# A change to a kernel

A Trainium2 kernel in Tile for eight cores. Each change is traced through the code before it is run; then its result is given, and at the end why.

## The inputs

From the reference program:

~~~python
kernel_name = 'mk_adj_preln_d4_adj_r2_d4028e'
~~~

The reference program's inputs, by name, type and shape, before any split over the cores:

~~~text
x: bfloat16 [3327, 256]
adj: bfloat16 [3327, 3327]
L0_gnn_W: bfloat16 [256, 256]
L0_gnn_a: bfloat16 [512, 1]
L0_gnn_wtrans: bfloat16 [512, 256]
L1_gnn_W: bfloat16 [256, 256]
L1_gnn_b: bfloat16 [256]
L2_gnn_weight: bfloat16 [256, 256]
L3_gnn_t: bfloat16 [1]
L3_gnn_weight: bfloat16 [256, 256]
~~~

## The kernel

This version passes the check below.

~~~python
from contextlib import ExitStack
from concourse import bass, mybir
from concourse.masks import make_identity
ALU = mybir.AluOpType
ACT = mybir.ActivationFunctionType
AX = mybir.AxisListType
BF = mybir.dt.bfloat16
F32 = mybir.dt.float32
I32 = mybir.dt.int32
N = 3327
D = 256
OWN = 416
NT = 4
SZ = [112, 112, 96, 96]
OFF = [0, 112, 224, 320]
KN = [7, 7, 6, 6]
K0 = [0, 7, 14, 20]
NK = 26
TAIL = 6
SH = 2
RING = 6
PW = 416 + SH
EPS = 1e-5
GROUPS = [list(range(8))]
def input_shard_spec():
    return {}
def kernel(tc, ins, outs):
    nc = tc.nc
    x, adj, out = ins["x"], ins["adj"], outs[0]
    with (
        tc.sbuf_pool(name="sb", bufs=1) as sb,
        tc.sbuf_pool(name="wk", bufs=2) as wk,
        tc.psum_pool(name="ps", bufs=1) as ps,
    ):
        def acc_tile(t, shape, dt, nm):
            return ps.tile(shape, dt, name=nm, tag=f"acc{t}")
        def z_tile(shape, dt, nm):
            return ps.tile(shape, dt, name=nm, tag="z", bufs=2)
        def m_tile(shape, dt, nm):
            return ps.tile(shape, dt, name=nm, tag="m", bufs=2)
        def load_rows(eng, pid, dst, src, f, t):
            body = bass.AP(src, 0, [[NK * f, 128], [f, NK - 1], [1, f]])
            kn = KN[t] - (t == 3)
            rows = body[bass.ds(pid * 16, 16), K0[t]:K0[t] + kn, :].rearrange("p a f -> a p f")
            eng.dma_start(out=dst[0:16 * kn, t, 0:f], in_=rows)
            if t == 3:
                tail = bass.AP(src, (NK - 1) * f, [[NK * f, 127], [1, f]])
                last = (pid * OWN + (OWN - 1)) % N
                eng.dma_start(out=dst[80:95, t, 0:f], in_=tail[bass.ds(pid * 16, 15), :])
                eng.dma_start(out=dst[95:96, t, 0:f], in_=src[bass.ds(last, 1), :])
        front = ExitStack()
        front.enter_context(tc.manual_schedule())
        W0 = sb.tile([128, 2, D], BF, name="W0")
        abc = sb.tile([128, 2, D], BF, name="abc")
        xin = sb.tile([128, NT, D], BF, name="xin")
        A = sb.tile([128, NT, 3328], BF, name="A")
        idf = sb.tile([128, 128], F32, name="idf")
        idb = sb.tile([128, 128], BF, name="idb")
        epst = sb.tile([128, 1], F32, name="epst")
        m1t = sb.tile([128, 1], F32, name="m1t")
        onesA = sb.tile([128, 32], BF, name="onesA")
        U2B = sb.tile([128, NK, 32], BF, name="U2B")
        sel = sb.tile([128, 2], F32, name="sel")
        mv = sb.tile([128, NT, 2], F32, name="mv")
        wh1 = sb.tile([128, NT], F32, name="wh1")
        T = sb.tile([128, NK, OWN], BF, name="T")
        PM = sb.tile([128, 2 * NK + RING, PW], BF, name="PM")
        MP, MM = PM[:, 0:NK], PM[:, NK:2 * NK]
        PX = sb.tile([128, NK + RING, OWN], BF, name="PX")
        rxA = sb.tile([128, NK, D + 2], BF, name="rxA")
        rxB = sb.tile([128, NK, D], BF, name="rxB")
        hM = sb.tile([128, NK, D], BF, name="hM")
        warm = hM[:, 0:2, :].rearrange("p k f -> p (k f)")
        nc.vector.memset(warm, 0.0)
        nc.gpsimd.memset(A[:, :, N:N + 1], 0.0)
        nc.scalar.dma_start(out=W0[:], in_=ins["L0_gnn_W"][:, :].rearrange("(b p) f -> p b f", p=128))
        nc.scalar.dma_start(out=abc[:], in_=ins["L0_gnn_a"][:, :].rearrange("(w f) o -> (o w) f", w=2).partition_broadcast(128))
        pid_s = nc.sync.partition_id()
        pid_a = nc.scalar.partition_id()
        pid_g = nc.gpsimd.partition_id()
        load_rows(nc.sync, pid_s, A, adj, N, 0)
        load_rows(nc.scalar, pid_a, xin, x, D, 1)
        load_rows(nc.sync, pid_s, xin, x, D, 0)
        load_rows(nc.sync, pid_s, xin, x, D, 2)
        load_rows(nc.gpsimd, pid_g, xin, x, D, 3)
        for t in range(1, NT):
            load_rows(nc.sync, pid_s, A, adj, N, t)
        nc.scalar.preload_act_table_set("natural_log_exp_and_others")
        def keep_warm(n):
            w = z_tile([128, 512], F32, "warmup")
            for _ in range(n):
                nc.tensor.matmul(w[:], lhsT=warm[:, 0:128], rhs=warm, start=True, stop=True)
        keep_warm(8)
        make_identity(nc, idf[:])
        nc.vector.memset(epst[:], EPS)
        nc.vector.memset(m1t[:], -1.0)
        nc.vector.memset(onesA[:], 0.0)
        nc.vector.memset(onesA[:, 0:1], 1.0)
        nc.vector.memset(mv[:], 1.0)
        nc.gpsimd.memset(wh1[:], 0.0)
        nc.gpsimd.memset(U2B[:], 0.0)
        nc.gpsimd.memset(MP[:, :, 0:1], 1.0)
        nc.gpsimd.memset(MP[:, :, 1:2], 0.0)
        nc.gpsimd.affine_select(out=MP[:, NK - 1, 0:1], in_=MP[:, NK - 1, 0:1], compare_op=ALU.is_ge, fill=0.0, base=126, pattern=[[0, 1]], channel_multiplier=-1)
        class Exchange:
            def __init__(self, dst, w):
                self.dst, self.w = dst, w
                self.es = ExitStack()
                self.cc = self.es.enter_context(tc.collective(replica_groups=GROUPS, shared_outs=[dst[:]], sems=NT))
                self.inc = [0] * NT
            def view(self, t):
                return self.dst[:, K0[t]:K0[t] + KN[t], 0:self.w]
            def send(self, t, src):
                self.inc[t] = self.cc.remote_dma_broadcast_einops(
                    self.view(t), src[:SZ[t], 0:self.w], remote_sem=self.cc.sems[t],
                    repeat="R (a p) f -> S (R p) a f", sizes={"p": 16})
            def finish(self):
                for t in range(NT):
                    self.cc.wait_inc(self.cc.sems[t], self.inc[t], acquire=[self.view(t)])
                self.es.close()
        def cols(t):
            return slice(SH + OFF[t], SH + OFF[t] + SZ[t])
        trs = {}
        def transposes(t, tj, tag):
            s = SZ[t]
            At = A[:s, t, :].rearrange("i (P k) -> i k P", k=NK)
            alloc = {"z": z_tile, "m": m_tile}.get(tag) or (lambda *a: acc_tile(tag, *a))
            pt = alloc([128, KN[tj], s], BF, f"tr{t}_{tj}")
            for a in range(KN[tj]):
                nc.tensor.matmul(pt[:, a, :], lhsT=At[:, K0[tj] + a, :], rhs=idb[:s, :s], is_transpose=True, start=True, stop=True)
            trs[t, tj] = pt
        def evac(t, tj, act=False):
            dst = T[:, K0[tj]:K0[tj] + KN[tj], OFF[t]:OFF[t] + SZ[t]]
            if act:
                nc.scalar.copy(dst, trs[t, tj][:])
            else:
                nc.vector.tensor_copy(dst, trs[t, tj][:])
        def mask(t, tj, eng=None):
            ks = slice(K0[tj], K0[tj] + KN[tj])
            (eng or nc.vector).tensor_scalar(out=MP[:, ks, cols(t)], in0=T[:, ks, OFF[t]:OFF[t] + SZ[t]], scalar1=0.0, scalar2=None, op0=ALU.is_gt)
        def strip_sum(pd, c, first, final, ones, src):
            nc.tensor.matmul(pd[32 * c:32 * c + 32, :], lhsT=ones, rhs=src, start=first, stop=final, tile_position=(0, 32 * c), skip_group_check=True)
        def stat(t):
            st = wk.tile([128, 6], F32, name="st")
            nc.vector.bn_stats(out=st[:SZ[t]], in_=xin[:SZ[t], t, :])
            nc.vector.bn_aggr(out=mv[:SZ[t], t, :], in_=st[:SZ[t]])
        lnv = sb.tile([128, NT], F32, name="lnv")
        rstd = sb.tile([128, NT], F32, name="rstd")
        nmr = sb.tile([128, NT], F32, name="nmr")
        mine0 = sb.tile([128, NT, D + 2], BF, name="mine0")
        own2 = sb.tile([128, NT], F32, name="own2")
        wab = sb.tile([128, 2, D], F32, name="wab")
        def inv_std(p):
            nc.scalar.activation(out=lnv[:, p], in_=mv[:, p, 1], func=ACT.Ln, bias=epst[:])
            nc.scalar.activation(out=rstd[:, p], in_=lnv[:, p], func=ACT.Exp, scale=-0.5)
        def shift(p):
            nc.vector.scalar_tensor_tensor(out=nmr[:, p], in0=mv[:, p, 0], scalar=-1.0, in1=rstd[:, p], op0=ALU.mult, op1=ALU.mult)
        def h0(t):
            s = SZ[t]
            nc.scalar.activation(out=mine0[:s, t, 0:D], in_=xin[:s, t, :], func=ACT.Relu, scale=rstd[:s, t:t + 1], bias=nmr[:s, t:t + 1])
        def dot(t, w, out):
            s = SZ[t]
            junk = wk.tile([128, D], F32, name="junk")
            nc.vector.tensor_tensor_reduce(out=junk[:s], in0=mine0[:s, t, 0:D], in1=wab[:s, w, :], scale=1.0, scalar=0.0, op0=ALU.mult, op1=ALU.add, accum_out=out[:s, t:t + 1])
        def split(p, s):
            hi, lo = mine0[:s, p, D], mine0[:s, p, D + 1]
            nc.vector.tensor_copy(hi, own2[:s, p])
            nc.vector.tensor_tensor(out=lo, in0=own2[:s, p], in1=hi, op=ALU.subtract)
        LO, HI = slice(0, 2), slice(2, 4)
        ex = Exchange(rxA, D + 2)
        wac = sb.tile([128, 2, 2], F32, name="wac")
        for b in range(2):
            for w in range(2):
                junk = wk.tile([128, D], F32, name="junk")
                nc.vector.tensor_tensor_reduce(out=junk[:], in0=W0[:, b, :], in1=abc[:, w, :], scale=1.0, scalar=0.0, op0=ALU.mult, op1=ALU.add, accum_out=wac[:, b, w:w + 1])
        nc.vector.tensor_copy(idb[:], idf[:])
        for w in range(2):
            pw = m_tile([128, D], F32, "pw")
            for b in range(2):
                nc.tensor.matmul(pw[:, b * 128:(b + 1) * 128], lhsT=wac[:, b, w:w + 1].to_broadcast([128, 128]), rhs=idf[:], start=True, stop=True)
            nc.scalar.copy(wab[:, w, :], pw[:])
        wacb = sb.tile([128, 2, 2], BF, name="wacb")
        nc.vector.tensor_copy(wacb[:], wac[:])
        for tj in range(4):
            transposes(0, tj, tj)
        def norms():
            for w in range(2):
                for b in range(2):
                    wcol = wacb[:, b, w:w + 1]
                    nc.tensor.matmul(pn[:, w:w + 1], lhsT=wcol.to_broadcast([128, 128]), rhs=wcol, start=(w == 0 and b == 0), stop=(b == 1), skip_group_check=True)
        pn = m_tile([128, 2], F32, "pn")
        nrm = sb.tile([128, 2], F32, name="nrm")
        lim = sb.tile([128, 1], F32, name="lim")
        fast = sb.tile([128, 1], F32, name="fast")
        sc = sb.tile([128, 1], F32, name="sc")
        fl = sb.tile([1, 1], I32, name="fl")
        xr = sb.tile([128, NT, D], F32, name="xr")
        norms()
        evac(0, 0, True)
        stat(0), stat(1)
        inv_std(LO)
        stat(2)
        shift(LO)
        h0(0), h0(1)
        stat(3)
        inv_std(HI)
        transposes(1, 0, "z")
        transposes(1, 1, "z")
        transposes(1, 2, 0)
        dot(0, 1, own2)
        shift(HI)
        h0(2), h0(3)
        dot(1, 1, own2)
        split(LO, 112)
        mask(0, 0, nc.gpsimd)
        ex.send(0, mine0[:, 0])
        ex.send(1, mine0[:, 1])
        for tj in range(1, 4):
            evac(0, tj, True)
        transposes(1, 3, 1)
        dot(2, 1, own2)
        nc.vector.tensor_copy(nrm[:], pn[:])
        dot(3, 1, own2)
        split(HI, 96)
        ex.send(2, mine0[:, 2])
        ex.send(3, mine0[:, 3])
        nc.vector.scalar_tensor_tensor(out=lim[:], in0=nrm[:, 0:1], scalar=0.64, in1=nrm[:, 1:2], op0=ALU.mult, op1=ALU.add)
        dot(0, 0, wh1)
        nc.vector.tensor_scalar(out=fast[:], in0=lim[:], scalar1=9.4, scalar2=None, op0=ALU.is_le)
        dot(1, 0, wh1)
        nc.vector.tensor_scalar(out=fl[:], in0=fast[0:1], scalar1=0.5, scalar2=None, op0=ALU.is_lt)
        nc.gpsimd.tensor_scalar(out=sc[:], in0=fast[:], scalar1=-0.2, scalar2=None, op0=ALU.mult)
        mask(0, 1, nc.gpsimd)
        dot(2, 0, wh1)
        dot(3, 0, wh1)
        transposes(2, 0, 2)
        transposes(2, 1, 3)
        evac(1, 0)
        evac(1, 2, True), evac(1, 3, True)
        ex.finish()
        w1bc = sb.tile([128, OWN], F32, name="w1bc")
        rho = sb.tile([128, OWN], BF, name="rho")
        pb = m_tile([128, OWN], F32, "pb")
        for t in range(NT):
            s = SZ[t]
            nc.tensor.matmul(pb[:, OFF[t]:OFF[t] + s], lhsT=wh1[:s, t:t + 1].to_broadcast([s, 128]), rhs=idf[:s, :s], start=True, stop=True)
        evac(1, 1)
        mask(1, 0)
        mask(0, 2, nc.gpsimd)
        evac(2, 1, True)
        evac(2, 0)
        transposes(3, 0, "m")
        flag = nc.values_load(fl[0:1, 0:1], min_val=0, max_val=1)
        nc.scalar.copy(w1bc[:], pb[:])
        mask(2, 0)
        transposes(3, 1, "z")
        transposes(2, 2, "z")
        evac(3, 0)
        nc.scalar.activation(out=rho[:], in_=w1bc[:], func=ACT.Exp, scale=0.8)
        nc.vector.tensor_reduce(out=sel[:], in_=idf[:].rearrange("p (c m) -> p m c", m=32)[:, 0:2, :], axis=AX.X, op=ALU.add)
        mask(3, 0)
        Wt = sb.tile([128, 4, D], BF, name="Wt")
        front.close()
        with tc.If(flag > 0):
            Ef = rxB[:].rearrange("p k f -> p (k f)").bitcast(F32)
            Xf = hM[:].rearrange("p k f -> p (k f)").bitcast(F32)
            X = Xf.rearrange("p (P k) -> p P k", k=NK)
            E3 = Ef.rearrange("p (k P) -> p k P", k=NK)
            wh2s = sb.tile([128, NK], F32, name="wh2s")
            ext = sb.tile([128, 2, NT], F32, name="ext")
            top = sb.tile([128, 2, NT], F32, name="top")
            nc.vector.tensor_tensor(out=wh2s[:], in0=rxA[:, :, D], in1=rxA[:, :, D + 1], op=ALU.add)
            nc.vector.tensor_tensor(out=E3, in0=idf[:].unsqueeze(1).to_broadcast([128, NK, 128]), in1=wh2s[:].unsqueeze(2).to_broadcast([128, NK, 128]), op=ALU.mult)
            for k in range(0, NK, 4):
                n = min(4, NK - k)
                pz = z_tile([128, 4, 128], F32, "pz")
                nc.tensor.matmul(pz[:, 0:n, :].rearrange("p k P -> p (k P)"), lhsT=m1t[:].to_broadcast([128, 128]), rhs=Ef[:, 128 * k:128 * (k + n)], start=True, stop=True)
                nc.scalar.activation(out=X[:, :, k:k + n].rearrange("p P k -> p k P"), in_=pz[:, 0:n, :], func=ACT.Copy, scale=-1.0)
            nc.vector.memset(ext[:], 0.0)
            for t in range(NT):
                s = SZ[t]
                for w in range(2):
                    nc.vector.tensor_scalar(out=Ef[:s], in0=A[:s, t, :], scalar1=0.0, scalar2=1.0, op0=ALU.is_gt, op1=ALU.subtract)
                    nc.vector.scalar_tensor_tensor(out=Ef[:s], in0=Ef[:s], scalar=1e30, in1=Xf[:s], op0=ALU.mult, op1=(ALU.add, ALU.subtract)[w])
                    nc.vector.tensor_reduce(out=ext[:s, w, t:t + 1], in_=Ef[:s], axis=AX.X, op=ALU.max)
            for w in range(2):
                nc.vector.tensor_tensor(out=ext[:, w], in0=wh1[:], in1=ext[:, w], op=(ALU.add, ALU.subtract)[w])
                nc.vector.scalar_tensor_tensor(out=top[:, w], in0=ext[:, w], scalar=0.2, in1=ext[:, w], op0=ALU.mult, op1=ALU.max)
            pts = []
            for w in range(2):
                pt = z_tile([128, OWN], F32, "pt")
                for t in range(NT):
                    s = SZ[t]
                    nc.tensor.matmul(pt[:, OFF[t]:OFF[t] + s], lhsT=top[:s, w, t:t + 1].to_broadcast([s, 128]), rhs=idf[:s, :s], start=True, stop=True)
                pts.append(pt)
            for k in range(0, NK, 8):
                n = min(8, NK - k)
                full = [128, n, OWN]
                Eg = Ef[:, 0:n * OWN].rearrange("p (k i) -> p k i", i=OWN)
                Xg = Xf[:, 0:n * OWN].rearrange("p (k i) -> p k i", i=OWN)
                nc.vector.tensor_tensor(out=Eg, in0=w1bc[:].unsqueeze(1).to_broadcast(full), in1=wh2s[:, k:k + n].unsqueeze(2).to_broadcast(full), op=ALU.add)
                nc.vector.scalar_tensor_tensor(out=Eg, in0=Eg, scalar=0.2, in1=Eg, op0=ALU.mult, op1=ALU.max)
                for w, dst in ((0, PX[:, k:k + n, :]), (1, MM[:, k:k + n, SH:])):
                    nc.vector.tensor_tensor(out=Xg, in0=Eg, in1=pts[w][:].unsqueeze(1).to_broadcast(full), op=ALU.subtract)
                    nc.vector.tensor_scalar(out=Xg, in0=Xg, scalar1=(1.0, -1.0)[w], scalar2=0.0, op0=ALU.mult, op1=ALU.min)
                    nc.scalar.activation(out=dst, in_=Xg, func=ACT.Exp)
        body0 = ExitStack()
        body0.enter_context(tc.manual_schedule())
        nc.sync.dma_start(out=Wt[:], in_=ins["L0_gnn_wtrans"][:, :].rearrange("(b p) f -> p b f", p=128))
        W1 = sb.tile([128, 2, D], BF, name="W1")
        nc.sync.dma_start(out=W1[:], in_=ins["L1_gnn_W"][:, :].rearrange("(b p) f -> p b f", p=128))
        W2r = sb.tile([128, 2, D], BF, name="W2r")
        nc.sync.dma_start(out=W2r[:], in_=ins["L2_gnn_weight"][:, :].rearrange("(b p) f -> p b f", p=128))
        W3 = sb.tile([128, 2, D], BF, name="W3")
        nc.sync.dma_start(out=W3[:], in_=ins["L3_gnn_weight"][:, :].rearrange("(b p) f -> p b f", p=128))
        b1 = sb.tile([128, D], BF, name="b1")
        nc.sync.dma_start(out=b1[:], in_=ins["L1_gnn_b"][:].unsqueeze(0).partition_broadcast(128))
        tsb = sb.tile([128, 1], BF, name="tsb")
        nc.sync.dma_start(out=tsb[:], in_=ins["L3_gnn_t"][:].unsqueeze(0).partition_broadcast(128))
        def spread(nm, pd):
            ds = wk.tile([128, OWN], F32, name="ds")
            nc.vector.tensor_copy(ds[:, 0:224], pd[:, 0:224])
            nc.scalar.copy(ds[:, 224:OWN], pd[:, 224:OWN])
            return ds
        def to_columns(nm, ds):
            pr = m_tile([128, NT, 2], F32, "pr" + nm)
            for t in range(NT):
                nc.tensor.matmul(pr[:SZ[t], t, :], lhsT=ds[:, OFF[t]:OFF[t] + SZ[t]], rhs=sel[:], start=True, stop=True)
            return pr
        def collect(nm, pr, res):
            nc.vector.tensor_copy(res[:112, 0:2, :], pr[:112, 0:2, :])
            nc.vector.tensor_copy(res[:96, 2:4, :], pr[:96, 2:4, :])
        rs = sb.tile([128, NT, 2], F32, name="rs")
        dsum = sb.tile([128, NT, 2], F32, name="dsum")
        lnd = sb.tile([128, NT], F32, name="lnd")
        neg = sb.tile([128, NT], F32, name="neg")
        dis = sb.tile([128, NT], F32, name="dis")
        rec = sb.tile([128, NT, 2], F32, name="rec")
        emp = sb.tile([128, NT], F32, name="emp")
        sg2 = sb.tile([128, 2, D], BF, name="sg2")
        Wd = sb.tile([128, 2, D], BF, name="Wd")
        ts = sb.tile([128, 1], F32, name="ts")
        omt = sb.tile([128, 1], F32, name="omt")
        cb = sb.tile([128, D], BF, name="cb")
        nc.gpsimd.memset(rs[:], 1.0)
        nc.gpsimd.memset(dsum[:], 1.0)
        accs = [acc_tile(t, [128, 4, SZ[t] + (SH if t == 0 else 0)], F32, f"y{t}") for t in range(NT)]
        Y0 = [SH, 0, 0, 0]
        def att(k, t):
            s = SZ[t]
            for sg, P, h in ((0, MP, rxA), (1, MM, hM)):
                lo = 0 if (t == 0 and sg == 0) else Y0[t]
                for b in range(2):
                    nc.tensor.matmul(accs[t][:, 2 * sg + b, lo:Y0[t] + s], lhsT=h[:, k, b * 128:(b + 1) * 128], rhs=P[:, k, SH + OFF[t] - Y0[t] + lo:SH + OFF[t] + s], start=(k == 0 and b == 0 and sg == 0), stop=(k == NK - 1), skip_group_check=True)
        wh2 = sb.tile([128, NK], F32, name="wh2")
        nw2 = sb.tile([128, NK], F32, name="nw2")
        v1 = sb.tile([128, NK], F32, name="v1")
        v2 = sb.tile([128, NK], F32, name="v2")
        u2 = sb.tile([128, NK], F32, name="u2")
        def factors(ks):
            nc.vector.tensor_tensor(out=wh2[:, ks], in0=rxA[:, ks, D], in1=rxA[:, ks, D + 1], op=ALU.add)
            nc.scalar.activation(out=U2B[:, ks, 1], in_=wh2[:, ks], func=ACT.Exp, scale=sc[:])
            nc.scalar.activation(out=v1[:, ks], in_=wh2[:, ks], func=ACT.Exp)
            nc.scalar.activation(out=v2[:, ks], in_=wh2[:, ks], func=ACT.Exp, scale=0.2)
            nc.vector.tensor_scalar(out=nw2[:, ks], in0=wh2[:, ks], scalar1=-0.8, scalar2=None, op0=ALU.mult)
            nc.vector.tensor_copy(u2[:, ks], U2B[:, ks, 1])
        def scores(k0):
            for d in range(2):
                k = k0 + d
                nc.scalar.activation(out=PM[:, 2 * NK + k % RING, SH:], in_=w1bc[:], func=ACT.Exp, scale=-0.8, bias=nw2[:, k:k + 1])
                if k % 3 == 2 and k > 6:
                    nc.scalar.activation(out=hM[:, k, :], in_=rxA[:, k, 0:D], func=ACT.Copy, scale=u2[:, k:k + 1])
                else:
                    nc.gpsimd.tensor_scalar(out=hM[:, k, :], in0=rxA[:, k, 0:D], scalar1=u2[:, k:k + 1], scalar2=None, op0=ALU.mult)
        def positive(k):
            nc.vector.tensor_scalar(out=PX[:, NK + k % RING, :], in0=rho[:], scalar1=v1[:, k:k + 1], scalar2=v2[:, k:k + 1], op0=ALU.mult, op1=ALU.max)
        def row_sums(k0):
            for d in range(2):
                strip_sum(pdd, d, k0 == 0, k0 + 2 == NK, onesA[:], MP[:, k0 + d, SH:])
            for d in range(2):
                strip_sum(pdd, 2 + d, k0 == 0, k0 + 2 == NK, U2B[:, k0 + d, :], MM[:, k0 + d, SH:])
        def degrees(ks):
            for k in ks:
                strip_sum(pdr, k % 4, k < 4, k >= NK - 4, onesA[:], T[:, k, :])
        factors(slice(0, 7))
        transposes(3, 2, "m")
        scores(0)
        positive(0), positive(1)
        mask(1, 1)
        evac(3, 1, True)
        transposes(2, 3, "z")
        late = {0: ((2, 1), (3, 1)), 6: ((1, 2),), 8: ((2, 2), (3, 2)), 10: ((0, 3),), 12: ((1, 3),), 14: ((2, 3), (3, 3))}
        back = {0: (2, 2), 2: (3, 2), 4: (2, 3), 6: (3, 3)}
        for k0 in range(0, NK, 2):
            kk, slot = slice(k0, k0 + 2), k0 % RING
            if k0 + 2 < NK:
                scores(k0 + 2)
                positive(k0 + 2), positive(k0 + 3)
            nc.vector.tensor_tensor(out=MM[:, kk, SH:], in0=PM[:, bass.ds(flag * (k0 - NK - slot) + (2 * NK + slot), 2), SH:], in1=MP[:, kk, SH:], op=ALU.min)
            nc.vector.tensor_tensor(out=MP[:, kk, SH:], in0=PX[:, bass.ds(flag * (k0 - NK - slot) + (NK + slot), 2), :], in1=MP[:, kk, SH:], op=ALU.mult)
            for t, tj in late.get(k0, ()):
                mask(t, tj)
            if k0 in back:
                evac(*back[k0], True)
            if k0 < NK - TAIL:
                for k in (k0, k0 + 1):
                    for t in range(NT):
                        att(k, t)
            if k0 == 0:
                factors(slice(7, NK))
                transposes(3, 3, "z")
                pdd = m_tile([128, OWN], F32, "pdd")
            if k0 < NK - TAIL:
                row_sums(k0)
            if k0 == 8:
                pdr = m_tile([128, OWN], F32, "pdr")
            if k0 in (8, 10, 12, 14):
                degrees(range((k0 - 8) * 13 // 4, (k0 - 6) * 13 // 4))
            if k0 == 16:
                nc.scalar.mul(Wt[:, 2:4, :], Wt[:, 2:4, :], -1.0)
                nc.vector.tensor_tensor(out=Wd[:], in0=Wt[:, 0:2, :], in1=Wt[:, 2:4, :], op=ALU.add)
            if k0 == 18:
                nc.scalar.activation(out=sg2[:], in_=W2r[:], func=ACT.Sign)
            if k0 == 22:
                dsr = spread("r", pdr)
        nc.gpsimd.tensor_copy(ts[:], tsb[:])
        nc.gpsimd.tensor_scalar(out=omt[:], in0=ts[:], scalar1=-1.0, scalar2=1.0, op0=ALU.mult, op1=ALU.add)
        def stats(t):
            s = SZ[t]
            st = wk.tile([128, 6], F32, name="st")
            nc.vector.bn_stats(out=st[:s], in_=xr[:s, t, :])
            m2 = wk.tile([128, 2], F32, name="m2", bufs=4)
            nc.vector.bn_aggr(out=m2[:s], in_=st[:s])
            return m2
        def norm_relu(t, m2, bias, dst):
            s = SZ[t]
            lv = wk.tile([128, 3], F32, name="lv")
            nc.scalar.activation(out=lv[:s, 0:1], in_=m2[:s, 1:2], func=ACT.Ln, bias=epst[:s])
            kw = {} if bias is None else {"bias": bias}
            nc.scalar.activation(out=lv[:s, 1:2], in_=lv[:s, 0:1], func=ACT.Exp, scale=-0.5, **kw)
            nc.vector.tensor_scalar(out=lv[:s, 2:3], in0=m2[:s, 0:1], scalar1=lv[:s, 1:2], scalar2=-1.0, op0=ALU.mult, op1=ALU.mult)
            nc.scalar.activation(out=dst, in_=xr[:s, t, :], func=ACT.Relu, scale=lv[:s, 1:2], bias=lv[:s, 2:3])
        def outgoing(nm):
            return wk.tile([128, D], BF, name=nm, tag="mine", bufs=8)
        zs, yts, m2s = {}, {}, {}
        def tail0(t, ks):
            for k in ks:
                att(k, t)
        def take0(t):
            s, y0 = SZ[t], Y0[t]
            yt = wk.tile([128, 4, 112], BF, name="yt")
            nc.scalar.copy(yt[:, 2:4, :s], accs[t][:, 2:4, y0:y0 + s])
            nc.vector.tensor_copy(yt[:, 0:2, :s], accs[t][:, 0:2, y0:y0 + s])
            yts[t] = yt
        def mean_row():
            hm = wk.tile([128, 2], BF, name="hm")
            nc.vector.tensor_scalar(out=hm[:], in0=accs[0][:, 0:2, 0], scalar1=1.0 / N, scalar2=None, op0=ALU.mult)
            pc = m_tile([128, D], F32, "pc")
            for b in range(2):
                nc.tensor.matmul(pc[:], lhsT=hm[:, b:b + 1].to_broadcast([128, 128]), rhs=Wd[:, b, :], start=(b == 0), stop=(b == 1))
            nc.scalar.copy(cb[:], pc[:])
        def project0(t):
            s, yt = SZ[t], yts[t]
            z = z_tile([128, 2, D], F32, "z0")
            dg = dgs[t]
            for sg in (1, 0):
                for b in range(2):
                    nc.tensor.matmul(z[:s, sg, :], lhsT=yt[:, 2 * sg + b, :s], rhs=Wt[:, 2 * sg + b, :], start=(b == 0), stop=(b == 1 and sg == 1), skip_group_check=True)
            nc.tensor.matmul(z[:s, 0, :], lhsT=dg[:s, :s], rhs=cb[:s, :], start=False, stop=True, skip_group_check=True)
            zs[t] = z
        def combine0(t):
            s, z = SZ[t], zs[t]
            u = wk.tile([128, D], F32, name="u")
            nc.scalar.activation(out=u[:s], in_=z[:s, 0, :], func=ACT.Identity, scale=rec[:s, t, 0:1], bias=1.0)
            zz = wk.tile([128, D], F32, name="zz")
            nc.vector.scalar_tensor_tensor(out=zz[:s], in0=z[:s, 1, :], scalar=rec[:s, t, 1:2], in1=u[:s], op0=ALU.mult, op1=ALU.add)
            m2s[t] = zz
        def elu0(t):
            s, zz = SZ[t], m2s[t]
            ez = wk.tile([128, D], F32, name="ez")
            nc.scalar.activation(out=ez[:s], in_=zz[:s], func=ACT.Exp, bias=m1t[:s])
            nc.vector.scalar_tensor_tensor(out=zz[:s], in0=ez[:s], scalar=1.0, in1=zz[:s], op0=ALU.min, op1=ALU.max)
            nc.vector.scalar_tensor_tensor(out=xr[:s, t, :], in0=zz[:s], scalar=-1.0, in1=xin[:s, t, :], op0=ALU.add, op1=ALU.add)
        def final0(t):
            s = SZ[t]
            m = outgoing("mine1")
            norm_relu(t, m2s[t], lnd[:s, t:t + 1], m[:s, :])
            ex.send(t, m)
        ex = Exchange(rxB, D)
        half = NK - TAIL // 2
        early, late = range(NK - TAIL, half), range(half, NK)
        for k0 in range(NK - TAIL, NK, 2):
            row_sums(k0)
            tail0(0, (k0, k0 + 1))
        dsd = spread("d", pdd)
        prr = to_columns("r", dsr)
        tail0(1, early)
        prd = to_columns("d", dsd)
        take0(0)
        collect("d", prd, dsum)
        nc.vector.scalar_tensor_tensor(out=rec[:], in0=dsum[:], scalar=0.0, in1=dsum[:], op0=ALU.is_equal, op1=ALU.add)
        nc.vector.reciprocal(rec[:], rec[:])
        nc.vector.tensor_scalar(out=emp[:], in0=dsum[:, :, 0], scalar1=0.0, scalar2=None, op0=ALU.is_equal)
        collect("r", prr, rs)
        nc.vector.tensor_scalar(out=lnd[:], in0=rs[:, :, 0], scalar1=1e-30, scalar2=None, op0=ALU.max)
        nc.vector.tensor_scalar(out=neg[:], in0=rs[:, :, 0], scalar1=0.0, scalar2=-1e30, op0=ALU.is_le, op1=ALU.mult)
        dgs = []
        for t in range(NT):
            s = SZ[t]
            dg = wk.tile([128, 112], BF, name="dg", bufs=4)
            nc.gpsimd.tensor_scalar(out=dg[:s, :s], in0=idb[:s, :s], scalar1=emp[:s, t:t + 1], scalar2=None, op0=ALU.mult)
            dgs.append(dg)
        mean_row()
        tail0(1, late)
        project0(0)
        nc.scalar.activation(out=lnd[:], in_=lnd[:], func=ACT.Ln)
        combine0(0)
        nc.vector.scalar_tensor_tensor(out=lnd[:], in0=lnd[:], scalar=-0.5, in1=neg[:], op0=ALU.mult, op1=ALU.add)
        take0(1)
        elu0(0)
        tail0(2, early)
        project0(1)
        tail0(2, late)
        combine0(1)
        m2s[0] = stats(0)
        take0(2)
        elu0(1)
        final0(0)
        tail0(3, early)
        project0(2)
        tail0(3, late)
        combine0(2)
        m2s[1] = stats(1)
        take0(3)
        elu0(2)
        final0(1)
        project0(3)
        combine0(3)
        m2s[2] = stats(2)
        elu0(3)
        final0(2)
        m2s[3] = stats(3)
        final0(3)
        nc.scalar.activation(out=dis[:], in_=lnd[:], func=ACT.Exp)
        body0.close()
        ex.finish()
        def layer(nm, rx, finish, extra=None):
            ac = [acc_tile(t, [128, 2, 112], F32, f"{nm}{t}") for t in range(NT)]
            seen = set()
            def passes(tj, ti):
                s = SZ[ti]
                for k in range(K0[tj], K0[tj] + KN[tj]):
                    for b in range(2):
                        nc.tensor.matmul(ac[ti][:, b, :s], lhsT=rx[:, k, b * 128:(b + 1) * 128], rhs=T[:, k, OFF[ti]:OFF[ti] + s], start=(ti not in seen), stop=(k == K0[3] + KN[3] - 1), skip_group_check=True)
                        seen.add(ti)
            for ti in range(NT):
                passes(0, ti)
            passes(1, 0), passes(1, 1), passes(2, 0), passes(3, 0)
            if extra:
                for t in range(NT):
                    extra(t)
            passes(2, 1)
            finish(0, ac)
            passes(3, 1)
            passes(1, 2)
            finish(1, ac)
            passes(2, 2), passes(3, 2)
            passes(1, 3)
            finish(2, ac)
            passes(2, 3), passes(3, 3)
            finish(3, ac)
        def project(t, ac, W, extra=None):
            s = SZ[t]
            yt = wk.tile([128, 4, 112], BF, name="yt")
            if extra is None:
                nc.scalar.copy(yt[:, 0, :s], ac[t][:, 0, :s])
                nc.vector.tensor_copy(yt[:, 1, :s], ac[t][:, 1, :s])
            else:
                nc.vector.scalar_tensor_tensor(out=yt[:, 0:2, :s], in0=ac[t][:, :, :s], scalar=ts[:], in1=extra, op0=ALU.mult, op1=ALU.add)
            z = z_tile([128, D], F32, "z")
            for b in range(2):
                nc.tensor.matmul(z[:s, :], lhsT=yt[:, b, :s], rhs=W[:, b, :], start=(b == 0), stop=(b == 1))
            return z
        ex1 = Exchange(rxA, D)
        def finish1(t, ac):
            s = SZ[t]
            z = project(t, ac, W1)
            zz = wk.tile([128, D], F32, name="zz")
            nc.vector.scalar_tensor_tensor(out=zz[:s], in0=z[:s], scalar=dis[:s, t:t + 1], in1=b1[:s], op0=ALU.mult, op1=ALU.add)
            nc.vector.scalar_tensor_tensor(out=xr[:s, t, :], in0=zz[:s], scalar=0.0, in1=xr[:s, t, :], op0=ALU.max, op1=ALU.add)
            m2 = stats(t)
            m = outgoing("mine2")
            nc.vector.tensor_scalar(out=m[:s, :], in0=xr[:s, t, :], scalar1=m2[:s, 0:1], scalar2=None, op0=ALU.is_gt)
            ex1.send(t, m)
        layer("a1", rxB, finish1)
        ex1.finish()
        W2 = sb.tile([128, 2, D], BF, name="W2")
        pw2 = m_tile([128, 2, D], BF, "pw2")
        for ob in range(2):
            for db in range(2):
                nc.tensor.matmul(pw2[:, db, ob * 128:(ob + 1) * 128], lhsT=sg2[:, ob, db * 128:(db + 1) * 128], rhs=idb[:], is_transpose=True, start=True, stop=True)
        nc.scalar.copy(W2[:], pw2[:])
        ex2 = Exchange(rxB, D)
        mine3 = []
        def finish2(t, ac):
            s = SZ[t]
            z = project(t, ac, W2)
            nc.vector.scalar_tensor_tensor(out=xr[:s, t, :], in0=z[:s], scalar=0.0, in1=xr[:s, t, :], op0=ALU.max, op1=ALU.add)
            m2 = stats(t)
            m = outgoing("mine3")
            norm_relu(t, m2, None, m[:s, :])
            ex2.send(t, m)
            mine3.append(m)
        layer("a2", rxA, finish2)
        ex2.finish()
        hT = [None] * NT
        def own_part(t):
            s = SZ[t]
            ph = m_tile([128, 2, 112], BF, "ph")
            for b in range(2):
                nc.tensor.matmul(ph[:, b, :s], lhsT=mine3[t][:s, b * 128:(b + 1) * 128], rhs=idb[:s, :s], is_transpose=True, start=True, stop=True)
            hT[t] = sb.tile([128, 2, 112], BF, name=f"hT{t}")
            nc.scalar.activation(out=hT[t][:, :, :s], in_=ph[:, :, :s], func=ACT.Copy, scale=omt[:])
        ex3 = Exchange(rxA, D)
        def finish3(t, ac):
            s = SZ[t]
            z = project(t, ac, W3, hT[t][:, :, :s])
            m = outgoing("mine4")
            nc.vector.tensor_tensor(out=m[:s, :], in0=z[:s], in1=xr[:s, t, :], op=ALU.add)
            ex3.send(t, m)
        layer("a3", rxB, finish3, own_part)
        ex3.finish()
        body = bass.AP(out, 0, [[NK * D, 128], [D, NK - 1], [1, D]])
        for t in range(NT):
            kn = KN[t] - (t == 3)
            nc.sync.dma_start(out=body[:, K0[t]:K0[t] + kn, :], in_=rxA[:, K0[t]:K0[t] + kn, 0:D])
        tail = bass.AP(out, (NK - 1) * D, [[NK * D, 127], [1, D]])
        nc.sync.dma_start(out=tail, in_=rxA[:127, NK - 1, 0:D])
~~~

## The check

Each version is built for the chip and then run in the instruction-level simulator with its race detector on. The run must end, and the outputs must be finite and agree with the reference within bounds. A version can fail by a data race, a semaphore race, a deadlock, NaN or inf, wrong values, a read of memory that it has not written, or a refusal by the build. The simulator fills memory that was never written with NaN and refuses most reads of bytes that still belong to an earlier tile. Tile gives a tile its slot at its first write; tiles of one tag take their slots in the order in which the code first writes them, while other ready work may be reordered; a deadlock over slots is found when the kernel is built.

## Change 1, to the kernel above

~~~diff
--- before.py
+++ after.py
@@ -260,7 +260,6 @@
         nc.vector.tensor_reduce(out=sel[:], in_=idf[:].rearrange("p (c m) -> p m c", m=32)[:, 0:2, :], axis=AX.X, op=ALU.add)
         mask(3, 0)
         Wt = sb.tile([128, 4, D], BF, name="Wt")
-        front.close()
         with tc.If(flag > 0):
             Ef = rxB[:].rearrange("p k f -> p (k f)").bitcast(F32)
             Xf = hM[:].rearrange("p k f -> p (k f)").bitcast(F32)
@@ -273,7 +272,7 @@
             nc.vector.tensor_tensor(out=E3, in0=idf[:].unsqueeze(1).to_broadcast([128, NK, 128]), in1=wh2s[:].unsqueeze(2).to_broadcast([128, NK, 128]), op=ALU.mult)
             for k in range(0, NK, 4):
                 n = min(4, NK - k)
-                pz = z_tile([128, 4, 128], F32, "pz")
+                pz = acc_tile(k // 4 % 2, [128, 4, 128], F32, "pz")
                 nc.tensor.matmul(pz[:, 0:n, :].rearrange("p k P -> p (k P)"), lhsT=m1t[:].to_broadcast([128, 128]), rhs=Ef[:, 128 * k:128 * (k + n)], start=True, stop=True)
                 nc.scalar.activation(out=X[:, :, k:k + n].rearrange("p P k -> p k P"), in_=pz[:, 0:n, :], func=ACT.Copy, scale=-1.0)
             nc.vector.memset(ext[:], 0.0)
@@ -288,7 +287,7 @@
                 nc.vector.scalar_tensor_tensor(out=top[:, w], in0=ext[:, w], scalar=0.2, in1=ext[:, w], op0=ALU.mult, op1=ALU.max)
             pts = []
             for w in range(2):
-                pt = z_tile([128, OWN], F32, "pt")
+                pt = acc_tile(2 + w, [128, OWN], F32, "pt")
                 for t in range(NT):
                     s = SZ[t]
                     nc.tensor.matmul(pt[:, OFF[t]:OFF[t] + s], lhsT=top[:s, w, t:t + 1].to_broadcast([s, 128]), rhs=idf[:s, :s], start=True, stop=True)
@@ -304,8 +303,6 @@
                     nc.vector.tensor_tensor(out=Xg, in0=Eg, in1=pts[w][:].unsqueeze(1).to_broadcast(full), op=ALU.subtract)
                     nc.vector.tensor_scalar(out=Xg, in0=Xg, scalar1=(1.0, -1.0)[w], scalar2=0.0, op0=ALU.mult, op1=ALU.min)
                     nc.scalar.activation(out=dst, in_=Xg, func=ACT.Exp)
-        body0 = ExitStack()
-        body0.enter_context(tc.manual_schedule())
         nc.sync.dma_start(out=Wt[:], in_=ins["L0_gnn_wtrans"][:, :].rearrange("(b p) f -> p b f", p=128))
         W1 = sb.tile([128, 2, D], BF, name="W1")
         nc.sync.dma_start(out=W1[:], in_=ins["L1_gnn_W"][:, :].rearrange("(b p) f -> p b f", p=128))
@@ -542,7 +539,7 @@
         m2s[3] = stats(3)
         final0(3)
         nc.scalar.activation(out=dis[:], in_=lnd[:], func=ACT.Exp)
-        body0.close()
+        front.close()
         ex.finish()
         def layer(nm, rx, finish, extra=None):
             ac = [acc_tile(t, [128, 2, 112], F32, f"{nm}{t}") for t in range(NT)]
~~~

### Trace

1. The hunks, in order.
 - `front.close()` before `with tc.If(flag > 0):` goes, so the manual-schedule context opened at the top stays open over the If.
 - `pz` moves from tag "z" (bufs=2) to `acc0`/`acc1` by `k // 4 % 2`; its shape stays [128, 4, 128] F32.
 - `pt` moves from "z" to `acc2`/`acc3` by `2 + w`; its shape stays [128, 416] F32.
 - The `body0` stack and its `manual_schedule()` go.
 - `body0.close()` becomes `front.close()`, after the `dis` activation and before the second `ex.finish()`.

2. PSUM space. The tags are acc0..acc3 with one buffer each, "z" with 2 and "m" with 2: 8 banks of 2 KiB. `pz` is 4*128*4 = 2048 bytes, exactly one bank. `pt` is 416*4 = 1664 bytes. The widest later acc tile, y0, is 4*114*4 = 1824 bytes. No tag grows past a bank, so the total stays at 8.

3. Are the acc slots free when the If writes them? acc0 held tr0_0, then tr1_2; `evac(1, 2, True)` precedes `ex.finish()`. acc1 held tr0_1, then tr1_3, read by `evac(1, 3, True)`. acc2 held tr0_2, then tr2_0, read by `evac(2, 0)`. acc3 held tr0_3, then tr2_1, read by `evac(2, 1, True)`. All four last readers stand in the code before the If.

4. Loop over `pz`: k = 0, 4, 8, 12, 16, 20, 24 gives acc0, acc1, acc0, acc1, acc0, acc1, acc0. Trip k=8 needs the k=0 tile released, whose only reader is the ScalarE Copy of that trip. The last trip has n = 2; the matmul writes `pz[:, 0:2, :]` and the activation reads the same part. No unwritten column is read.

5. Pair `pts`: w=0 lands in acc2 and w=1 in acc3, both live through the k = 0, 8, 16, 24 loop. They are separate tags, so neither replaces the other. The four start=True matmuls in each tile write disjoint columns (112+112+96+96 = 416). The Trainium skill says `first_mm` clears bits, not data, and nothing accumulates here, so earlier columns survive.

6. Why the z tag matters: at the If, "z" holds tr3_1 and tr2_2. Their readers are `evac(3, 1, True)` after the If and `evac(2, 2, True)` at k0=0. Would kept program order deadlock on them? A `pz` in "z" would wait for an evacuation written after the If; with acc tags nothing inside the If asks for "z". This question closes with the two tag edits.

7. Slots after the If, in written order. "m": tr3_2 follows pb, read by `nc.scalar.copy(w1bc[:], pb[:])`. pdd follows tr3_0, read by `evac(3, 0)`. pdr, at k0=8, follows tr3_2, evacuated at k0=2. "z": tr2_3 follows tr3_1, and `evac(3, 1, True)` stands just before it. tr3_3 at k0=0 follows tr2_2, whose evac stands earlier in that trip. z0 comes after evacs (2,3) and (3,3) at k0=4 and 6. Every release precedes the next owner, so program order contains no cycle.

8. y0..y3 in acc0..acc3 are first written by `att(0, t)`. The previous owners are `pz` or `pt` when the branch exists, with readers inside the If. `accs` covers the same bytes as before, and k=0, b=0, sg=0 still starts each bank.

9. Does the If lose an ordering when the manual context spans it? Its writes to hM, rxB, PX and MM meet later `scores`, sends and min/mult reads by tile history. Tile derives those semaphores from accesses; the removed lines carry no explicit wait. `flag` is loaded by `values_load` before the If, as before.

10. The second exchange opens inside the manual context and finishes after it closes, as `body0` had it. rxB is received only after the If's use of `Ef`; that dependency is unchanged in text. W1, W2r and similar loads write fresh tiles.

11. Whether the builder accepts an If inside `manual_schedule()` is not shown in the printed lines, so the risk remains but no failure follows from it. SBUF is unchanged in tile list.

12. Weighing: no printed line yields a fault. The riskiest new access is the first `pz` write into acc0, closed by `evac(1, 2, True)`; the riskiest ordering, "z" across the If, is closed by the tag move. The forecast is a pass, with builder refusal or deadlock as the remaining doubt.

Verdict before the run: it passes the check (chance of passing: 72 in 100).

### Result

The version passed the check.

## Why change 1 passed

A near version deadlocked:

~~~text
concourse.bass_interp.DeadlockException: Deadlock detected!
Tile pz_412 (needed by I-406, BassTileConditionalBlock from kernel.py::263) is waiting for a slot of tag 'z' of pool 'ps' (bufs=2); all of that tag's slots are held by tr2_2_394, tr3_1_386.
If the tiles on a line above must be live at the same time, raise bufs= for their tag or give some of them another tag.
Core 0, ins I-504, InstDMACopy from kernel.py::306 deadlocked waiting for instruction I-406, BassTileConditionalBlock from kernel.py::263 to start in instruction I-504
Core 0, ins I-506, InstDMACopy from kernel.py::308 deadlocked waiting for instruction I-504, InstDMACopy from kernel.py::306 to start in instruction I-506
[cut]
~~~

From that version to this one:

~~~diff
--- before.py
+++ after.py
@@ -273,5 +273,5 @@
             for k in range(0, NK, 4):
                 n = min(4, NK - k)
-                pz = z_tile([128, 4, 128], F32, "pz")
+                pz = acc_tile(k // 4 % 2, [128, 4, 128], F32, "pz")
                 nc.tensor.matmul(pz[:, 0:n, :].rearrange("p k P -> p (k P)"), lhsT=m1t[:].to_broadcast([128, 128]), rhs=Ef[:, 128 * k:128 * (k + n)], start=True, stop=True)
                 nc.scalar.activation(out=X[:, :, k:k + n].rearrange("p P k -> p k P"), in_=pz[:, 0:n, :], func=ACT.Copy, scale=-1.0)
@@ -288,5 +288,5 @@
             pts = []
             for w in range(2):
-                pt = z_tile([128, OWN], F32, "pt")
+                pt = acc_tile(2 + w, [128, OWN], F32, "pt")
                 for t in range(NT):
                     s = SZ[t]
~~~

The change leaves one manual-schedule context open across the If, so the place most likely to break was the pool slots the If needs. When the If is reached, tag "z" (`bufs=2`) is held by tr3_1 and tr2_2. Their readers, `evac(3, 1, True)` and, through `back`, `evac(2, 2, True)` at k0=0, are both written after the If.

The near version shows the result: `pz = z_tile([128, 4, 128], F32, "pz")` makes the conditional block wait for a "z" slot, and its message names tr2_2_394 and tr3_1_386 as the holders. The evacuations that would free them are likely held behind the block by the kept program order; the printed lines of the message do not name them.

Here `pz = acc_tile(k // 4 % 2, [128, 4, 128], F32, "pz")` and `pt = acc_tile(2 + w, [128, OWN], F32, "pt")` use acc0 to acc3. The last occupants there, tr1_2, tr1_3, tr2_0 and tr2_1, are all evacuated by lines before the If. The next owners, y0 to y3, come after its last reads of `pz` and `pts`. The original kernel passed with `z_tile`; there `front.close()` stood before the If and `body0` opened only after it, and that this let the later evacuations run first is likely.

On a chip. No chip run of this version is shown, and a pass in the simulator leaves that open.

The trace in hindsight. The forecast was right. Step 6 decided it: it named both holders of "z" and their readers after the If, and closed on the two tag edits; the near version's message names the same holders. Step 3 supplies the other half: the four evacuations of acc0 to acc3 that are written before the If. Step 11 left to the builder whether an If may stand inside `manual_schedule()`; the pass settles that it may. Steps 7 and 8 are consistent with the pass: no later slot cycle was found by the build.

To carry over. When a manual-schedule region is stretched over a conditional block, list for each tag the block allocates the tiles holding its slots at that point, and check that their last readers are written before the block.
